# A change to a kernel

A Trainium2 kernel in raw Bass. Each change is traced through the code before it is run; then its result is given, and at the end why.

## The inputs

From the reference program:

~~~python
kernel_name = 'mk_decoder_preln_d1_seqx_r2_07b9dd'
~~~

The reference program's inputs, by name, type and shape:

~~~text
x: float32 [2, 2048, 512]
ctx_1024: float32 [2, 154, 512]
L0_attn_w_qkv: float32 [512, 1536]
L0_attn_proj_matrix: float32 [16, 32, 128]
L0_attn_w_out: float32 [512, 512]
L0_attn_b_out: float32 [512]
L0_xattn_Wq: float32 [512, 512]
L0_xattn_bq: float32 [512]
L0_xattn_Wk: float32 [512, 512]
L0_xattn_bk: float32 [512]
L0_xattn_Wv: float32 [512, 512]
L0_xattn_bv: float32 [512]
L0_xattn_Wo: float32 [512, 512]
L0_xattn_bo: float32 [512]
L0_ffn_router_w: float32 [512, 8]
L0_ffn_w_gate: float32 [8, 512, 256]
L0_ffn_w_up: float32 [8, 512, 256]
L0_ffn_w_down: float32 [8, 256, 512]
L0_ffn_ws_gate: float32 [512, 512]
L0_ffn_ws_up: float32 [512, 512]
L0_ffn_ws_down: float32 [512, 512]
~~~

## The kernel

This version passes the check below. Parts that the changes do not touch are left out, as marked.

~~~python
import itertools
from contextlib import ExitStack
import concourse.bass as bass
import numpy as np
from concourse import mybir
F32 = mybir.dt.float32
F32R = mybir.dt.float32r
BF16 = mybir.dt.bfloat16
ALU = mybir.AluOpType
ACT = mybir.ActivationFunctionType
AX = mybir.AxisListType
P = 128
HI, LO = 0, 1
PASSES = ((HI, HI), (HI, LO), (LO, HI))
D = 512
C = D // P
H = 16
HD = D // H
HG = P // HD
G = H // HG
F = 128
TB = 512
TT = TB // P
# ... lines 24 to 31 left out
UNIT = 2 * C * FE + FT * D
# ... lines 33 to 35 left out
def primed(ctx, nc, sems, name):
    sems.append(ctx.enter_context(nc.semaphore(name)))
    return sems[-1]
def prime(nc, pause, sems):
    with nc.Block() as block:
        @block.gpsimd
        def _(pool):
# ... lines 43 to 46 left out
def x3_slot(stage, n):
    first = UNIT + n % X3_SLOTS * X3_PART
    return stage[:, first:first + X3_PART]
# ... lines 50 to 52 left out
class Tally:
    def __init__(self, jobs, banks):
        self.pos = {key: n for n, (key, _, _) in enumerate(jobs)}
        self.jobs, self.banks, self.n = jobs, banks, len(jobs)
        self.n_act = sum(a for _, a, _ in jobs)
        self.n_dve = sum(d for _, _, d in jobs)
    def filled(self, key):
        return self.pos[key] + 1
    def act(self, key):
        return sum(a for _, a, _ in self.jobs[:self.pos[key] + 1])
    def dve(self, key):
        return sum(d for _, _, d in self.jobs[:self.pos[key] + 1])
    def bank(self, key):
        return self.pos[key] % self.banks
def constants():
    ident = np.eye(P, dtype=np.float32)
    quad = np.arange(P) // HD
    key = np.arange(P) % HD
    mask = (quad[:, None] == np.arange(HG)).astype(np.float32)
    mask_keys = mask * (key < KREM)[:, None]
    one_col = np.zeros((P, G, HD), np.float32)
# ... lines 74 to 92 left out
        "ident": ident, "small": small, "one_col": one_col.reshape(P, -1), "rem_ones": rem_ones.reshape(P, -1),
        "spread": spread.reshape(P, -1), "minus": minus.reshape(P, -1), "lower": lower.reshape(P, -1),
    }
def decoder_kernel(nc, a, out):
    NB = a["x"].shape[0]
    BLK = a["x"].shape[1] // TB
    NBLK = NB * BLK
    x_blk = a["x"].rearrange("b (k t p) d -> (b k) p t d", t=TT, p=P)
    out_bat = out.rearrange("b (n p) d -> b p n d", p=P)
    x2_dram = nc.dram_tensor("x2_scratch", [NBLK, P, TT * D], F32).ap()
    q_dram = nc.dram_tensor("q_scratch", [NBLK, 2, HD, H * TB], F32).ap()
    x1_dram = nc.dram_tensor("x1_scratch", [NBLK, P, TT * D], F32).ap()
    xq_dram = nc.dram_tensor("xq_scratch", [NBLK, P, C * TB], F32).ap()
    x3_dram = nc.dram_tensor("x3_scratch", [NBLK, P, C * TB], F32).ap()
    with ExitStack() as whole:
        ident = whole.enter_context(nc.sbuf_tensor("ident", [P, P], F32))
        half = whole.enter_context(nc.sbuf_tensor("half", [P, TT], F32))
        stage = whole.enter_context(nc.sbuf_tensor("stage", [P, 3 * C * D], F32))
        with ExitStack() as linear:
            kv_w = linear.enter_context(nc.sbuf_tensor("kv_w", [P, NB, H, HD], F32))
            ks_w = linear.enter_context(nc.sbuf_tensor("ks_w", [P, NB, H, HD], F32))
            project(nc, a, NBLK, BLK, x_blk, q_dram, ident, kv_w, ks_w, half, stage)
            attend_linear(nc, a, NBLK, BLK, x_blk, q_dram, x1_dram, xq_dram, ident, kv_w, ks_w, half, stage)
        attend_cross(nc, a, NB, BLK, x1_dram, xq_dram, x2_dram, x3_dram, ident, half, stage)
        experts(nc, a, NB, BLK, x2_dram, x3_dram, out_bat, ident, stage)
# ... lines 118 to 133 stand in the diff
            if m + 1 < NBLK:
                jobs += [(m, "V", 0), (m, "V", 1), (m + 1, "T", 0), (m, "V", 2), (m + 1, "T", 1), (m, "V", 3),
                         (m + 1, "T", 2), (m + 1, "T", 3)]
            else:
                jobs += [(m, "V", t) for t in range(TT)]
        return jobs
    def length(key):
# ... lines 141 to 150 stand in the diff
                pieces.append((key, ns[0], ns[-1] + 1))
# ... lines 152 to 159 stand in the diff
    JOBS += [(1, "KV"), (1, "KS")]
    POS = {key: n for n, key in enumerate(JOBS)}
    ACT_AT, DVE_AT, n_act, n_dve = {}, {}, 0, 0
    for key in JOBS:
        n_act += key[1] in ("T", "Q", "K", "V")
        n_dve += key[1] != "V"
        ACT_AT[key], DVE_AT[key] = n_act, n_dve
    with ExitStack() as ctx:
        def sb(name, shape, dt=F32):
            return ctx.enter_context(nc.sbuf_tensor("pr_" + name, shape, dt))
        def sem(name):
            return ctx.enter_context(nc.semaphore("pr_" + name))
        w = sb("w", [P, 2, 3, C, D], F32R)
        f_w = sb("f_w", [3 * HD, H, F], F32R)
        x = sb("x", [P, TT, D])
        xt = sb("xt", [P, 2, C, TB], F32R)
        kq = sb("kq", [P, 2, C, TB], F32R)
        k3 = sb("k3", [3 * HD, H, TB], F32R)
        v = sb("v", [P, 2, TT, D])
        kp = sb("kp", [P, KP_SLOTS, HG * F])
        stats = sb("stats", [P, TT, 6])
        mv = sb("mv", [P, TT, 2])
        rstd = sb("rstd", [P, TT])
        pause = sb("pause", [P, 1])
        ones = sb("ones", [P, 2])
        kv_sum = sb("kv_sum", [P, G * F])
# ... lines 186 to 192 stand in the diff
        zero_set = sem("zero_set")
        w_hi, w_lo, f_hi, f_lo = sem("w_hi"), sem("w_lo"), sem("f_hi"), sem("f_lo")
        filled, act_read, dve_read = sem("filled"), sem("act_read"), sem("dve_read")
        kp_full, relu_set, e_set, kp_set = sem("kp_full"), sem("relu_set"), sem("e_set"), sem("kp_set")
        stats_set, aggr_set, var_set = sem("stats_set"), sem("aggr_set"), sem("var_set")
        rstd_set, xn_set = sem("rstd_set"), sem("xn_set")
# ... lines 199 to 204 stand in the diff
        with nc.Block() as block:
            @block.sync
            def _(sp):
                def load_x(m):
                    if m:
                        sp.wait_ge(filled, POS[(m - 1, "T", TT - 1)] + 1)
                    sp.dma_start(x[:], x_blk[m]).then_inc(x_in, 16)
                def queries_out(m, part):
                    sp.wait_ge(dve_read, DVE_AT[(m, "Q", 2 * part + 1)])
                    groups = slice(2 * part, 2 * part + 2)
                    for s in (HI, LO):
                        for j in range(HG):
                            sp.dma_start(q_dram[m, s].rearrange("d (g j t) -> d g j t", g=G, j=HG)[:, groups, j],
                                         kq[j * HD:(j + 1) * HD, s, groups].bitcast(F32)).then_inc(q_out[part], 16)
# ... lines 219 to 225 stand in the diff
                            sp.dma_start(k3[r * HD:(r + 1) * HD].rearrange("p (g j) t -> p g j t", j=HG)[:, groups, j]
                                         .bitcast(F32),
                                         kq[j * HD:(j + 1) * HD, s, groups].bitcast(F32)).then_inc(k3_in[part], 16)
                load_x(0)
                sp.dma_start(ident[:], a["ident"]).then_inc(const_in, 16)
                w_src = a["w_qkv"].rearrange("(c p) (n d) -> p c n d", p=P, n=3)
                for n in range(3):
                    sp.dma_start(staged(stage, n), w_src[:, :, n]).then_inc(w_in[n], 16)
                sp.dma_start(kp[0:3 * HD, 0:G].rearrange("p a f -> p (a f)"), a["features3"]).then_inc(f_in, 16)
# ... lines 235 to 243 stand in the diff
                        sp.dma_start(staged(stage, 1), a["w_out"].rearrange("(c p) n -> p c n", p=P)).then_inc(next_in, 16)
# ... lines 245 to 251 stand in the diff
            @block.gpsimd
            def _(pool):
                nc.gpsimd.memset(half[:], -0.5).then_inc(const_set, 1)
                nc.gpsimd.memset(ones[:], 1.0).then_inc(const_set, 1)
                nc.gpsimd.memset(ks_sum[:], 0.0).then_inc(zero_set, 1)
                nc.gpsimd.memset(ks_w[:], 0.0).then_inc(zero_set, 1)
                def reciprocal_std(m):
                    pool.wait_ge(var_set, m + 1)
                    nc.gpsimd.tensor_tensor(rstd[:], mv[:, :, 1], half[:], ALU.pow).then_inc(rstd_set, 1)
                pool.wait_ge(const_set, 1)
                reciprocal_std(0)
                reciprocal_std(1)
                pool.wait_ge(zero_set, 1)
                for i in range(NBLK):
                    for n in range(STEPS):
                        step = STEPS * i + n
                        pool.wait_ge(kp_set, step + 1)
                        if n // TT == 0 and step >= STEPS or n % TT:
# ... lines 270 to 276 stand in the diff
                def split_w(n):
                    act.wait_ge(w_in[n], 16)
                    nc.scalar.copy(w[:, HI, n], staged(stage, n)).then_inc(w_hi, 1)
                def take(key):
                    m, kind, n = key
                    act.wait_ge(filled, POS[key] + 1)
                    if kind == "T":
                        nc.scalar.copy(xt[:, HI, :, n * P:(n + 1) * P],
                                       bank_of(key)[:].rearrange("p (c n) -> p c n", c=C)).then_inc(act_read, 1)
                    elif kind == "V":
                        if m >= 2:
                            act.wait_ge(kv_step, STEPS * (m - 1))
# ... lines 289 to 297 stand in the diff
                    take((0, "T", t))
                split_w(1)
                split_w(2)
# ... lines 301 to 308 stand in the diff
                                act.wait_ge(ks_step, step - KP_SLOTS + 1)
                            elif step == 0:
                                act.wait_ge(f_lo, 1)
                            act.wait_ge(kp_full, step + 1)
                            nc.scalar.activation(slot(step), pk[step % KP_BANKS][:], ACT.Relu, scale=-1.0)\
# ... lines 314 to 320 stand in the diff
            def _(dve):
                def split_w(n):
                    dve.wait_ge(w_hi, n + 1)
                    nc.vector.tensor_tensor(w[:, LO, n], staged(stage, n), w[:, HI, n].bitcast(F32),
                                            ALU.subtract).then_inc(w_lo, 1)
                def tile_stats(m, t):
                    if t == 0:
                        dve.wait_ge(x_in, 16 * (m + 1))
                    nc.vector.bn_stats(stats[:, t], x[:, t]).then_inc(stats_set, 1)
                def variance(m):
                    dve.wait_ge(stats_set, TT * (m + 1))
                    nc.vector.tensor_copy(pause[:], half[:, 0:1])
                    for t in range(TT):
                        nc.vector.bn_aggr(mv[:, t], stats[:, t]).then_inc(aggr_set, 1)
                    dve.wait_ge(aggr_set, TT * (m + 1))
                    nc.vector.tensor_scalar(mv[:, :, 1], mv[:, :, 1], EPS, None, ALU.add).then_inc(var_set, 1)
                def norm(m, t):
                    dve.wait_ge(rstd_set, m + 1)
                    nc.vector.tensor_scalar(x[:, t], x[:, t], mv[:, t, 0:1], rstd[:, t:t + 1],
                                            ALU.subtract, ALU.mult).then_inc(xn_set, 1)
                def take(key):
                    kind, n = key[1:]
                    dve.wait_ge(act_read, ACT_AT[key])
                    if kind == "T":
                        part = slice(n * P, (n + 1) * P)
                        nc.vector.tensor_tensor(xt[:, LO, :, part], bank_of(key)[:].rearrange("p (c n) -> p c n", c=C),
                                                xt[:, HI, :, part].bitcast(F32), ALU.subtract).then_inc(dve_read, 1)
                    else:
                        nc.vector.tensor_tensor(kq[:, LO, n], bank_of(key)[:], kq[:, HI, n].bitcast(F32),
                                                ALU.subtract).then_inc(dve_read, 1)
                def take_kv(b):
# ... lines 352 to 358 stand in the diff
                        .then_inc(dve_read, 1)
                def ks_out(b):
                    if b == 0:
                        dve.wait_ge(zero_set, 2)
                    dve.wait_ge(filled, POS[(b, "KS")] + 1)
                    flat = ks_w[:, b].rearrange("p h d -> p (h d)")
                    for j in range(HG):
                        last = nc.vector.tensor_copy(flat[:, j * HD:(H - HG + j) * HD + G:HG * HD + 1],
                                                     bank_of((b, "KS"))[:, 2 * j:2 * (H - HG + j) + 1:2 * HG])
                        last.then_inc(*((dve_read, 1) if j == HG - 1 else (sums_set, 1)))
                dve.wait_ge(const_set, 1)
                for t in range(TT):
                    tile_stats(0, t)
                variance(0)
                for t in range(TT):
                    norm(0, t)
                split_w(0)
                for t in range(TT):
                    take((0, "T", t))
                split_w(1)
                split_w(2)
                dve.wait_ge(f_hi, 1)
                low_rows = slice(2 * HD, 3 * HD)
# ... lines 382 to 410 stand in the diff
            @block.tensor
            def _(pe):
                def bank_free(key):
                    n = POS[key] - BANKS
                    if n >= 0 and JOBS[n][1] == "V":
                        pe.wait_ge(act_read, ACT_AT[JOBS[n]])
                    elif n >= 0:
                        pe.wait_ge(dve_read, DVE_AT[JOBS[n]])
                def piece(key, lo, hi):
                    kind = key[1]
                    if lo == 0:
                        bank_free(key)
                        ready(key)
                    out = bank_of(key)
                    for n in range(lo, hi):
                        if kind == "T":
                            m, t = key[0], key[2]
                            mm = nc.tensor.transpose(out[:, n * P:(n + 1) * P], x[:, t, n * P:(n + 1) * P], ident[:])
                        elif kind == "KV":
                            mm = nc.tensor.transpose(out[:, n * P:(n + 1) * P], kv_sum[:, n * P:(n + 1) * P], ident[:])
                        elif kind == "KS":
                            mm = nc.tensor.matmul(out[:, 2 * n:2 * n + 2], ks_sum[:, key[0], n * F:(n + 1) * F], ones[:],
                                                  start=True, stop=True, skip_group_check=True)
                        else:
                            c, (s, m) = n // 3, PASSES[n % 3]
                            g = key[2]
                            cols = slice(g * P, (g + 1) * P)
                            if kind == "V":
                                mm = nc.tensor.matmul(out[:], xt[:, s, c, cols], w[:, m, 2, c], start=(n == 0),
                                                      stop=(n == MM - 1))
                            else:
                                mm = nc.tensor.matmul(out[:], w[:, s, "QK".index(kind), c, cols], xt[:, m, c],
                                                      start=(n == 0), stop=(n == MM - 1))
                    if hi == length(key):
                        mm.then_inc(filled, 1)
                def ready(key):
                    m, kind = key[:2]
                    if kind == "T":
                        pe.wait_ge(xn_set, TT * m + key[2] + 1)
                    elif kind == "KV":
                        pe.wait_ge(kv_taken, m + 1)
# ... lines 452 to 458 stand in the diff
                def features(i, n):
                    g, t = n // TT, n % TT
                    step = STEPS * i + n
                    if t == 0 and g % 2 == 0:
                        pe.wait_ge(k3_in[g // 2], 16 * K3_DMAS * (i + 1))
                    if step == 0:
                        pe.wait_ge(f_lo, 1)
                    if step >= KP_BANKS:
                        pe.wait_ge(kp_set, step - KP_BANKS + 1)
                    for j in range(HG):
                        mm = nc.tensor.matmul(pk[step % KP_BANKS][:, j * F:(j + 1) * F],
# ... lines 470 to 485 stand in the diff
                pe.wait_ge(const_in, 16)
# ... lines 487 to 501 stand in the diff
def attend_linear(nc, a, NBLK, BLK, x_blk, q_dram, x1_dram, xq_dram, ident, kv_w, ks_w, half, stage):
    qp_pair = lambda n: [("QP", 2 * n), ("QP", 2 * n + 1)]
    JOBS = (qp_pair(0) + [("O", 0)] + qp_pair(1) + [("O", 1)] + qp_pair(2)
            + [("O", 2)] + qp_pair(3) + [("T", 0), ("O", 3)] + qp_pair(4) + [("T", 1)] + qp_pair(5) + [("T", 2)]
            + qp_pair(6) + [("T", 3)] + qp_pair(7) + [("XQ", 0), ("XQ", 1), ("XQ", 2)]
            + [("R", g) for g in range(G)] + [("XQ", 3)])
    POS = {key: n for n, key in enumerate(JOBS)}
    LAST_POS = {key: n for n, key in enumerate(j for j in JOBS if j[0] not in ("QP", "R"))}
    NJ, BANKS, QSLOTS, ESLOTS = len(JOBS), 4, 8, 4
    FIRST = H + G
    assert NJ % BANKS == 0 and FIRST % BANKS == 0
    with ExitStack() as ctx:
        def sb(name, shape, dt=F32):
            return ctx.enter_context(nc.sbuf_tensor("li_" + name, shape, dt))
        def sem(name):
            return primed(ctx, nc, sems, "li_" + name)
        sems = []
        f_w = sb("f_w", [3 * HD, H, F], F32R)
        wo = sb("wo", [P, 2, C, D], F32R)
        wq = sb("wq", [P, 2, C, D], F32R)
        spread_raw = sb("spread_raw", [P, G, P])
        spread = sb("spread", [P, G, P], F32R)
        rec = sb("rec", [P, 2, TB], F32R)
        bias = sb("bias", [P, D])
        bq = sb("bq", [P, C])
        x = sb("x", [P, TT, D])
        q3 = sb("q3", [3 * HD, H, TB], F32R)
# ... lines 529 to 540 left out
        bank = [ctx.enter_context(nc.psum_tensor(f"li_bank{n}", [P, 512], F32)) for n in range(BANKS)]
        p_num = [ctx.enter_context(nc.psum_tensor(f"li_p_num{n}", [P, 512], F32)) for n in range(2)]
        p_den = ctx.enter_context(nc.psum_tensor("li_p_den", [P, 512], F32))
# ... lines 544 to 553 left out
        f_raw = stage[0:3 * HD, 0:H * F].rearrange("p (h f) -> p h f", h=H)
        def pos(turn):
            return LAST_POS if isinstance(turn, int) and turn == NBLK - 1 else POS
        def job(turn, key):
            return FIRST + NJ * turn + pos(turn)[key]
        def bank_of(turn, key):
            return bank[pos(turn)[key] % BANKS]
# ... lines 561 to 564 left out
        def bank_ahead(block, key):
            return bank[key[1] % BANKS] if is_first(block) else bank_of(block - 1, key)
        def turns(engine, body):
            for b in range(NBLK // BLK):
                with engine.Fori(0, BLK - 1) as k:
                    body(k + BLK * b, b, True)
                body(BLK * b + BLK - 1, b + 1, b + 1 < NBLK // BLK)
        with nc.Block() as block:
            @block.sync
            def _(sp):
                def load_q(i):
                    for r, part in enumerate((HI, LO, HI)):
                        sp.dma_start(q3[r * HD:(r + 1) * HD].bitcast(F32).rearrange("p h t -> p (h t)"),
                                     q_dram[i, part]).then_inc(q_in, 16)
                for g in range(G):
                    for r, part in enumerate((HI, LO, HI)):
                        cols = slice(g * HG * TB, (g + 1) * HG * TB)
                        sp.dma_start(q3[r * HD:(r + 1) * HD].bitcast(F32).rearrange("p h t -> p (h t)")[:, cols],
                                     q_dram[0, part][:, cols]).then_inc(q0_in[g], 16)
# ... lines 584 to 604 left out
                with sp.Fori(0, NBLK - 2) as i:
                    turn(i, 2)
                turn(NBLK - 2, 1)
                turn(NBLK - 1, 0)
                sp.wait_ge(next_in, 1 + 48)
                sp.wait_ge(x1_out, 1 + 16 * NBLK)
                sp.wait_ge(xq_out, 1 + 16 * NBLK)
            @block.gpsimd
            def _(pool):
                pool.wait_ge(const_in, 1 + 48)
                rows = bias[:].rearrange("p (o d) -> p o d", o=1).broadcast_to([P, TT, D])
                with pool.Fori(0, NBLK) as i:
# ... lines 617 to 623 left out
            def _(act):
                def heads(i, lo, hi):
                    for h in range(lo, hi + 1):
                        if h < hi:
# ... lines 628 to 630 left out
                        if h > lo:
# ... lines 632 to 683 left out
            def _(dve):
                def heads(i, b, lo, hi):
                    for h in range(lo, hi):
# ... lines 687 to 724 left out
                def norm(i, t):
                    dve.wait_ge(rstd_set, 2 + TT * i + t)
                    if t >= 2:
                        dve.wait_ge(filled, 2 + job(i, ("T", t - 2)))
                    nc.vector.tensor_scalar(xn[:, t % 2], x[:, t], mv[:, t, 0:1], rstd[:, t:t + 1],
                                            ALU.subtract, ALU.mult).then_inc(xn_set, 1)
                def turned(i, t):
                    part = slice(t * P, (t + 1) * P)
                    dve.wait_ge(turn_hi, 2 + TT * i + t)
                    nc.vector.tensor_tensor(u_ln[:, LO, :, part], bank_of(i, ("T", t))[:].rearrange("p (c n) -> p c n", c=C),
                                            u_ln[:, HI, :, part].bitcast(F32), ALU.subtract).then_inc(dve_read, 1)
                def turn(i, b, more):
# ... lines 737 to 743 left out
                    norm(i, 0)
                    next_heads(2)
                    add_out(i, 2)
                    norm(i, 1)
# ... lines 748 to 750 left out
                    norm(i, 2)
                    next_heads(4)
                    turned(i, 1)
                    norm(i, 3)
# ... lines 755 to 769 left out
                lo_rows = slice(2 * HD, 3 * HD)
# ... lines 771 to 786 left out
            def _(pe):
                def bank_free(n):
                    if not (isinstance(n, int) and n < BANKS):
                        pe.wait_ge(dve_read, 2 + n - BANKS)
# ... lines 791 to 795 left out
                def heads(i, lo, hi):
                    if lo == 0 and not is_first(i):
                        pe.wait_ge(q_in, 1 + 48 * i)
                    for h in range(lo, hi):
# ... lines 800 to 804 left out
                def attend_group(i, b, g):
# ... lines 806 to 811 left out
                    def dens():
                        for j in range(HG):
                            mm = nc.tensor.matmul(p_den[j * HD:(j + 1) * HD, :], ks_w[:, b, HG * g + j], slot(j),
                                                  start=(g == 0), stop=(g == G - 1), skip_group_check=True)
                        mm.then_inc(heads_used, 1)
                    def nums():
                        for j in range(HG):
                            mm = nc.tensor.matmul(p_num[g % 2][j * HD:(j + 1) * HD, :], kv_w[:, b, HG * g + j], slot(j),
# ... lines 820 to 892 left out
def attend_cross(nc, a, NB, BLK, x1_dram, xq_dram, x2_dram, x3_dram, ident, half, stage):
# ... lines 894 to 897 left out
    JOBS = mx_jobs(0) + [(0, "MT")]
# ... lines 899 to 904 left out
    NJ, BANKS, SBANKS = len(JOBS), 3, 2
    EARLY = 3
    assert NJ % BANKS == 0 and BLK * NS % SBANKS == 0
    with ExitStack() as ctx:
        def sb(name, shape, dt=F32):
            return ctx.enter_context(nc.sbuf_tensor("cr_" + name, shape, dt))
        def sem(name):
            return primed(ctx, nc, sems, "cr_" + name)
# ... lines 913 to 916 left out
        v_rem = sb("v_rem", [P, G, HG, HD])
        one_col = sb("one_col", [P, G, HD])
# ... lines 919 to 942 left out
        bank = [ctx.enter_context(nc.psum_tensor(f"cr_bank{n}", [P, 512], F32)) for n in range(BANKS)]
        s_bank = [ctx.enter_context(nc.psum_tensor(f"cr_s_bank{n}", [P, 512], F32)) for n in range(SBANKS)]
        p_num = [ctx.enter_context(nc.psum_tensor(f"cr_p_num{n}", [P, 512], F32)) for n in range(2)]
        p_den = ctx.enter_context(nc.psum_tensor("cr_p_den", [P, 512], F32))
        w_hi, w_lo, const_in, late_in, zero_set = sem("w_hi"), sem("w_lo"), sem("const_in"), sem("late_in"), sem("zero_set")
        next_in = sem("next_in")
        cast_in = ctx.enter_context(nc.semaphore("cr_cast_in"))
# ... lines 950 to 968 left out
        def bank_of(k, *what):
            return bank[POS[(k, *what)] % BANKS]
        with nc.Block() as block:
            @block.sync
            def _(sp):
                def load_context(b):
                    sp.dma_start(ctx_t[:], a["ctxT"][b].rearrange("(c p) n -> p c n", p=P)).then_inc(ctx_in, 16)
                def batch(b, more):
# ... lines 977 to 981 left out
                    for k in range(BLK):
# ... lines 983 to 990 left out
                        if k == 2 and not more:
                            sp.wait_ge(ctx_mm, 1 + (G + 2) * NB)
                            sp.dma_start(stage[:, 0:UNIT], a["units"][0]).then_inc(next_in, 16)
# ... lines 994 to 1007 left out
                with sp.Fori(0, NB - 1) as b:
                    batch(b, True)
                batch(NB - 1, False)
                sp.wait_ge(next_in, 1 + 16 * (1 + X3_SLOTS))
                sp.wait_ge(x2_out, 1 + 16 * NB * BLK)
                sp.wait_ge(x3_out, 1 + 16 * NB * BLK)
            @block.gpsimd
            def _(pool):
# ... lines 1016 to 1020 left out
                with pool.Fori(0, NB * BLK) as i:
# ... lines 1022 to 1028 left out
            def _(act):
                nc.scalar.copy(wo[:, HI], wo_raw).then_inc(w_hi, 1)
                act.wait_ge(const_in, 1 + 48)
                with act.Fori(0, NB) as b:
# ... lines 1033 to 1050 left out
                    for k in range(BLK):
                        for n in range(NS):
# ... lines 1053 to 1055 left out
                            nc.scalar.activation(ring[:, n % SLOTS], s_bank[n % SBANKS][:], ACT.Exp,
                                                 scale=float(HD) ** -0.5).then_inc(s_read, 1)
# ... lines 1058 to 1066 left out
            def _(dve):
# ... lines 1068 to 1072 left out
                with dve.Fori(0, NB) as b:
# ... lines 1074 to 1078 left out
                    for g in range(G + 1):
                        if g < G:
# ... lines 1081 to 1083 left out
                            for lo, cols in ((0, slice(0, P)), (HG * P, slice(P, P + KPAD))):
# ... lines 1085 to 1087 left out
                                nc.vector.tensor_tensor(tmp[:, g % 2, lo:lo + HG * n].rearrange("p (j k) -> p j k", j=HG),
# ... lines 1089 to 1099 left out
                    rows = small[:, HG:2 * HG].rearrange("p (j o) -> p j o", o=1).broadcast_to([P, HG, HD])
# ... lines 1101 to 1137 left out
                    def norm(k, t):
                        dve.wait_ge(rstd_set, 2 + (TT * BLK * b + TT * k + t))
                        if t >= 2:
                            dve.wait_ge(filled, 2 + job(b, k, "T", t - 2))
                        nc.vector.tensor_scalar(xn[:, t % 2], x[:, t], mv[:, t, 0:1], rstd[:, t:t + 1],
                                                ALU.subtract, ALU.mult).then_inc(xn_set, 1)
# ... lines 1144 to 1158 left out
                    for k in range(BLK):
# ... lines 1160 to 1182 left out
                        norm(k, 0)
                        add_out(k, 2)
                        norm(k, 1)
                        turned(k, 0)
                        add_out(k, 3)
                        norm(k, 2)
                        turned(k, 1)
                        norm(k, 3)
# ... lines 1191 to 1195 left out
            def _(pe):
                with pe.Fori(0, NB) as b:
# ... lines 1198 to 1207 left out
                    for out, lo in ((bank[2], 0), (s_bank[0], P + KPAD)):
                        for c in range(C):
                            mm = nc.tensor.matmul(out[:], ctx_t[:, c, lo:lo + P], wv[:, c], start=(c == 0),
# ... lines 1211 to 1216 left out
                    def bank_free(k, *what):
                        n = POS[(k, *what)]
                        if n >= BANKS:
                            pe.wait_ge(dve_read, 2 + (NJ * b + n - BANKS))
                    def maxima(k, n):
                        q = xq[k % 2][:].rearrange("p s (g n) -> p s g n", g=G)
                        t, unit = n // SU, n % SU
                        part = slice(t * P, (t + 1) * P)
# ... lines 1225 to 1227 left out
                        if unit < G:
                            mm = nc.tensor.matmul(bank_of(k, "MX", t, unit)[:], q[:, HI, unit, part],
                                                  k_w[:, HI, unit, 0:HG * P], start=True, stop=True)
                        else:
                            for g in range(G):
                                mm = nc.tensor.matmul(bank_of(k, "MX", t, G)[:, g * P:(g + 1) * P], q[:, HI, g, part],
# ... lines 1234 to 1261 left out
                    def attend_group(k, g):
# ... lines 1263 to 1265 left out
                        def dens():
                            if g == 0:
                                pe.wait_ge(den_set, 1 + (b * BLK + k))
                            for j in range(HG):
                                nc.tensor.matmul(p_den[j * HD:(j + 1) * HD, :], one_col[:, g], slot[j], start=(g == 0),
# ... lines 1271 to 1273 left out
                        def nums():
                            pe.wait_ge(num_taken, n if k or g >= 2 else 1 + G * BLK * b)
                            for j in range(HG):
                                h = HG * g + j
                                nc.tensor.matmul(p_num[g % 2][j * HD:(j + 1) * HD, :], v_w[:, h * HD:(h + 1) * HD],
# ... lines 1279 to 1308 left out
                    for k in range(BLK):
                        i = b * BLK + k
                        more = k + 1 < BLK
                        first = EARLY if k else 0
                        for n in range(NS):
                            if n >= first:
                                unit(k, n)
                                if more:
                                    share = lambda m: NS * (m - first) // (NS - first)
# ... lines 1318 to 1322 left out
                        def spread_out(g, half, last):
# ... lines 1324 to 1326 left out
                            if last:
                                mm.then_inc(filled, 1)
                        pe.wait_ge(rec_set, 2 + 2 * i)
                        for g in range(BANKS):
# ... lines 1331 to 1333 left out
                        for g in range(BANKS):
                            spread_out(g, 1, True)
                        for g in range(BANKS, G):
# ... lines 1337 to 1354 left out
def experts(nc, a, NB, BLK, x2_dram, x3_dram, out_bat, ident, stage):
    NT = BLK * TT
    WG, WU, WD = 0, C * FE, 2 * C * FE
    with ExitStack() as ctx:
        def sb(name, shape, dt=F32):
            return ctx.enter_context(nc.sbuf_tensor("ex_" + name, shape, dt))
        def sem(name):
            return primed(ctx, nc, sems, "ex_" + name)
# ... lines 1363 to 1381 left out
        pg = [ctx.enter_context(nc.psum_tensor(f"ex_pg{n}", [P, 512], F32)) for n in range(2 * FT)]
        pd = [ctx.enter_context(nc.psum_tensor(f"ex_pd{n}", [P, 512], F32)) for n in range(4)]
# ... lines 1384 to 1396 left out
        STEPS = 2 * BLK
        HALF = X3_PART
        NX = BLK * C * TB // HALF
        lg = [(s_g, h)[k // FT][0:E, k % FT] for k in range(BLK)]
        with nc.Block() as block:
            @block.sync
            def _(sp):
# ... lines 1404 to 1418 left out
                for b in range(NB):
                    with sp.Fori(0, UNITS) as e:
                        sp.wait_ge(w_lo, 1 + e + (b * UNITS + 1))
                        sp.dma_start(w_raw, a["units"][e + 1]).then_inc(w_in, 16)
                    more = b + 1 < NB
# ... lines 1424 to 1426 left out
                    for k in range(BLK):
                        sp.wait_ge(d_taken, 1 + TT * (PAIRS * STEPS * (b + 1) - BLK + k + 1))
# ... lines 1429 to 1437 left out
                for k in range(BLK):
                    sp.wait_ge(out_done[k], 1 + 16 * NB)
            @block.gpsimd
            def _(pool):
                nc.gpsimd.memset(share[:], 1.0).then_inc(share_set, 1)
            @block.scalar
            def _(act):
                for b in range(NB):
                    if b:
                        act.wait_ge(gu_full, 1 + 2 * FT * STEPS * PAIRS * b)
                    for n in range(NX):
                        k, part = n // 2, n % 2
# ... lines 1450 to 1452 left out
                        nc.scalar.copy(x3[:, HI, k, part * HALF:(part + 1) * HALF], x3_slot(stage, m)).then_inc(x3_hi, 1)
# ... lines 1454 to 1460 left out
                    with act.Fori(0, PAIRS) as p:
                        q = p + b * PAIRS
                        for s in range(STEPS):
                            step = q * STEPS + s
# ... lines 1465 to 1478 left out
            def _(dve):
# ... lines 1480 to 1483 left out
                def take_logits(b, k):
                    if b:
                        dve.wait_ge(ht_lo, 1 + FT * STEPS * PAIRS * b)
# ... lines 1487 to 1525 left out
                for b in range(NB):
                    for n in range(NX):
                        k, part = n // 2, slice((n % 2) * HALF, (n % 2 + 1) * HALF)
                        dve.wait_ge(x3_hi, 1 + NX * b + n + 1)
                        nc.vector.tensor_tensor(x3[:, LO, k, part], x3_slot(stage, NX * b + n),
                                                x3[:, HI, k, part].bitcast(F32), ALU.subtract).then_inc(x3_lo, 1)
# ... lines 1532 to 1542 left out
                    with dve.Fori(0, PAIRS) as p:
                        q = p + b * PAIRS
                        for s in range(STEPS):
                            step = q * STEPS + s
# ... lines 1547 to 1561 left out
                        add_down(b, p * 2, q * STEPS + (STEPS - 1), STEPS - 1)
            @block.tensor
            def _(pe):
                pe.wait_ge(r_lo, 2)
                def router(b):
                    for k in range(BLK):
                        pe.wait_ge(x3_lo, 1 + NX * b + 2 * k + 2)
                        if b:
                            pe.wait_ge(h_set, 1 + FT * STEPS * PAIRS * b)
# ... lines 1571 to 1578 left out
                    if b:
                        pe.wait_ge(d_taken, 1 + PAIRS * STEPS * TT * b)
# ... lines 1581 to 1613 left out
                for b in range(NB):
                    router(b)
                    pe.wait_ge(lt_taken, 1 + b + 1)
                    with pe.Fori(0, PAIRS) as p:
                        q = p + b * PAIRS
                        for s in range(STEPS):
                            if s % BLK == 0:
                                pe.wait_ge(w_lo, 1 + q * 2 + (s // BLK + 1))
                            gate_up(s, q * STEPS + s)
                            if s:
                                down(s - 1, q * STEPS + (s - 1))
                        down(STEPS - 1, q * STEPS + (STEPS - 1))
def kernel(**inputs):
# ... lines 1627 to 1630 left out
    features = np.zeros((P, G, HG, F), np.float32)
    for h in range(H):
        g, j = h // HG, h % HG
        features[j * HD:(j + 1) * HD, g, j] = proj[h]
    ctx = f["ctx_1024"].transpose(0, 2, 1)
    rest = np.concatenate([ctx[:, :, P:], np.repeat(ctx[:, :, -1:], KPAD - KREM, 2)], 2)
    ctx_t = np.concatenate([ctx[:, :, :P], rest, rest, rest, rest, rest], 2)
# ... lines 1638 to 1642 left out
    units = [np.concatenate([chunks(g), chunks(u), chunks(d)], 1) for g, u, d in zip(gates, ups, downs)]
    router = np.zeros((D, P), np.float32)
    router[:, :E] = f["ffn_router_w"]
    arrays = {
        "x": f["x"], "w_qkv": f["attn_w_qkv"], "features": features.reshape(P, -1),
        "features3": np.concatenate([proj.transpose(1, 0, 2).reshape(HD, -1)] * 3, 0), "w_out": f["attn_w_out"],
# ... lines 1649 to 1652 left out
        "router": router, "units": np.stack(units + units[:1]),
# ... lines 1654 to 1657 left out
    aps = {k[3:]: nc.dram_tensor(k, v.shape, mybir.dt.from_np(v.dtype), kind="ExternalInput").ap()
           for k, v in arrays.items()}
    out = nc.dram_tensor("out", f["x"].shape, F32, kind="ExternalOutput").ap()
# ... lines 1661 to 1663 left out
~~~

## The check

Each version is built for the chip and then run in the instruction-level simulator with its race detector on. The run must end, and the outputs must be finite and agree with the reference within bounds. A version can fail by a data race, a semaphore race, a deadlock, NaN or inf, wrong values, a read of memory that it has not written, or a refusal by the build. The simulator fills memory that was never written with NaN and refuses most reads of bytes that still belong to an earlier tile. The race detector takes semaphore waits and drains, with what follows from them, as order. Queue order serves between TensorE's matmuls and transposes, except in the row-tile case below; on another engine it does not order a compute instruction's write after an earlier compute instruction's read, whatever the distance. It also counts as data races, when nothing orders them, two engines on one PSUM bank and 32-partition quadrant, reads included; two matmuls from different row tiles of one tiling mode into one bank and quadrant; and two Pool instructions in which different Q7 cores both read or both write the same 16 partitions, the cores being counted from each operand's start partition. A wait on an engine's compute instruction covers its earlier compute instructions. Most reads of SBUF or PSUM bytes last written under another tensor's name are refused, padding included.

## Change 1, to the kernel above

~~~diff
--- before.py
+++ after.py
@@ -118,16 +118,17 @@
 def project(nc, a, NBLK, BLK, x_blk, q_dram, ident, kv_w, ks_w, half, stage):
     NB = NBLK // BLK
     STEPS = G * TT
-    LAG = 2
-    KP_SLOTS, KP_BANKS, BANKS = 5, 3, 3
+    LAST = NBLK - 1
+    KP_SLOTS, KP_BANKS, BANKS = 6, 4, 3
     MM = C * len(PASSES)
     PARTS = 2
     K3_DMAS, Q_DMAS = 3 * HG, 2 * HG
     KV_BODY = BLK
     def body_jobs(i):
         m, jobs = i + 1, []
+        if m <= LAST + 1:
+            jobs += [(m if m < LAST else LAST, "Q", g) for g in range(G)] if m != LAST else []
         if m < NBLK:
-            jobs += [(m, "Q", g) for g in range(G)]
             if i == KV_BODY:
                 jobs += [(0, "KV"), (0, "KS")]
             jobs += [(m, "K", g) for g in range(G)]
@@ -141,10 +142,9 @@
         return {"T": TT, "KV": G, "KS": H}.get(key[1], MM)
     def plan(i):
         units = [(key, n) for key in body_jobs(i) for n in range(length(key))]
-        last = STEPS - 1
         steps = []
-        for s in range(STEPS):
-            part = units[len(units) * s // last:len(units) * (s + 1) // last] if s < last else []
+        for g in range(G):
+            part = units[len(units) * g // G:len(units) * (g + 1) // G]
             pieces = []
             for key, group in itertools.groupby(part, lambda unit: unit[0]):
                 ns = [n for _, n in group]
@@ -152,8 +152,8 @@
             steps.append(pieces)
         return steps
     PLANS = {i: plan(i) for i in range(-1, NBLK)}
-    def ends(i, n):
-        return [key for key, _, hi in PLANS[i][n] if hi == length(key)]
+    def ends(i, g):
+        return [key for key, _, hi in PLANS[i][g] if hi == length(key)]
     JOBS = [(0, "T", t) for t in range(TT)]
     for i in range(-1, NBLK):
         JOBS += body_jobs(i)
@@ -186,7 +186,7 @@
         ks_sum = sb("ks_sum", [P, NB, H * F])
         pj = [ctx.enter_context(nc.psum_tensor(f"pr_pj{n}", [P, 512], F32)) for n in range(BANKS)]
         pk = [ctx.enter_context(nc.psum_tensor(f"pr_pk{n}", [P, 512], F32)) for n in range(KP_BANKS)]
-        p_kv = [ctx.enter_context(nc.psum_tensor(f"pr_p_kv{b}", [P, 512], F32)) for b in range(NB)]
+        p_kv = ctx.enter_context(nc.psum_tensor("pr_p_kv", [P, 512], F32))
         w_in, x_in = [sem(f"w_in{n}") for n in range(3)], sem("x_in")
         q_out, k3_in = [sem(f"q_out{n}") for n in range(PARTS)], [sem(f"k3_in{n}") for n in range(PARTS)]
         f_in, next_in, const_in, const_set = sem("f_in"), sem("next_in"), sem("const_in"), sem("const_set")
@@ -199,6 +199,8 @@
         kv_step, ks_step, kv_taken, sums_set = sem("kv_step"), sem("ks_step"), sem("kv_taken"), sem("sums_set")
         def bank_of(key):
             return pj[POS[key] % BANKS]
+        q_before_k = lambda m: m + 1 if m < LAST else m
+        k_before_q = lambda m: m if m < LAST else m + 1
         def slot(n):
             return kp[:, n % KP_SLOTS]
         f_raw = kp[0:3 * HD, 0:G].rearrange("p a (j f) -> p (a j) f", f=F)
@@ -219,7 +221,7 @@
                 def keys_out(m, part):
                     sp.wait_ge(dve_read, DVE_AT[(m, "K", 2 * part + 1)])
                     if m:
-                        sp.wait_ge(kp_full, STEPS * (m - 1) + (part + 1) * STEPS // PARTS)
+                        sp.wait_ge(kp_full, STEPS * (m - 1) + TT * (2 * part + 2))
                     groups = slice(2 * part, 2 * part + 2)
                     for r, s in enumerate((HI, LO, HI)):
                         for j in range(HG):
@@ -235,9 +237,10 @@
                 load_x(1)
                 for i in range(-1, NBLK - 1):
                     m = i + 1
-                    for part in range(PARTS):
+                    for part in range(PARTS if m < LAST else 0):
                         queries_out(m, part)
                     keys_out(m, 0)
+                    keys_out(m, 1)
                     if i == 0:
                         sp.wait_ge(w_lo, 3)
                         sp.dma_start(stage[0:3 * HD, 0:H * F], a["features3"]).then_inc(next_in, 16)
@@ -245,7 +248,8 @@
                         sp.dma_start(staged(stage, 2), a["WqT"].rearrange("(c p) n -> p c n", p=P)).then_inc(next_in, 16)
                     if m + 2 < NBLK:
                         load_x(m + 2)
-                    keys_out(m, 1)
+                for part in range(PARTS):
+                    queries_out(LAST, part)
                 for part in range(PARTS):
                     sp.wait_ge(q_out[part], 16 * Q_DMAS * NBLK)
                 sp.wait_ge(next_in, 48)
@@ -270,7 +274,7 @@
                             pool.wait_ge(ks_step, step)
                         part = ks_sum[:, i // BLK, n // TT * HG * F:(n // TT + 1) * HG * F]
                         nc.gpsimd.tensor_tensor(part, part, slot(step), ALU.add).then_inc(ks_step, 1)
-                        if n == 6 and i + 2 < NBLK:
+                        if n == 2 * TT - 1 and i + 2 < NBLK:
                             reciprocal_std(i + 2)
             @block.scalar
             def _(act):
@@ -289,9 +293,9 @@
                         nc.scalar.copy(v[:, m % 2, n], bank_of(key)[:]).then_inc(act_read, 1)
                     else:
                         if kind == "Q" and m:
-                            act.wait_ge(k3_in[n // 2], 16 * K3_DMAS * m)
+                            act.wait_ge(k3_in[n // 2], 16 * K3_DMAS * k_before_q(m))
                         if kind == "K":
-                            act.wait_ge(q_out[n // 2], 16 * Q_DMAS * (m + 1))
+                            act.wait_ge(q_out[n // 2], 16 * Q_DMAS * q_before_k(m))
                         nc.scalar.copy(kq[:, HI, n], bank_of(key)[:]).then_inc(act_read, 1)
                 split_w(0)
                 for t in range(TT):
@@ -301,8 +305,8 @@
                 act.wait_ge(f_in, 16)
                 nc.scalar.copy(f_w[:], f_raw).then_inc(f_hi, 1)
                 for i in range(-1, NBLK):
-                    for n in range(STEPS):
-                        if i >= 0:
+                    for g in range(G):
+                        for n in range(TT * g, TT * g + TT) if i >= 0 else ():
                             step = STEPS * i + n
                             if step >= KP_SLOTS:
                                 act.wait_ge(kv_step, step - KP_SLOTS + 1)
@@ -314,7 +318,7 @@
                                 .then_inc(relu_set, 1)
                             act.wait_ge(relu_set, step + 1)
                             nc.scalar.activation(slot(step), slot(step), ACT.Exp, scale=-1.0).then_inc(e_set, 1)
-                        for key in ends(i, n):
+                        for key in ends(i, g):
                             if key[1] in ("T", "Q", "K", "V"):
                                 take(key)
             @block.vector
@@ -352,7 +356,7 @@
                     dve.wait_ge(kv_step, STEPS * BLK * (b + 1))
                     if b:
                         dve.wait_ge(filled, POS[(b - 1, "KV")] + 1)
-                    nc.vector.tensor_copy(kv_sum[:], p_kv[b][:]).then_inc(kv_taken, 1)
+                    nc.vector.tensor_copy(kv_sum[:], p_kv[:]).then_inc(kv_taken, 1)
                 def kv_out(b):
                     dve.wait_ge(filled, POS[(b, "KV")] + 1)
                     nc.vector.tensor_copy(kv_w[:, b].rearrange("p h d -> p (h d)"), bank_of((b, "KV"))[:])\
@@ -382,29 +386,28 @@
                 nc.vector.tensor_tensor(f_w[low_rows], f_raw[low_rows], f_w[low_rows].bitcast(F32), ALU.subtract)\
                     .then_inc(f_lo, 1)
                 for i in range(-1, NBLK):
-                    for n in range(STEPS):
-                        if i >= 0:
+                    if i == KV_BODY:
+                        take_kv(0)
+                    for g in range(G):
+                        for n in range(TT * g, TT * g + TT) if i >= 0 else ():
                             step = STEPS * i + n
                             dve.wait_ge(e_set, step + 1)
                             nc.vector.scalar_tensor_tensor(slot(step), pk[step % KP_BANKS][:], 0.0, slot(step),
                                                            ALU.max, ALU.add).then_inc(kp_set, 1)
-                        for key in ends(i, n):
+                        if g == 2 and i + 2 < NBLK:
+                            for t in range(TT):
+                                norm(i + 2, t)
+                        for key in ends(i, g):
                             if key[1] == "KV":
                                 kv_out(key[0])
                             elif key[1] == "KS":
                                 ks_out(key[0])
                             elif key[1] != "V":
                                 take(key)
-                        if i == KV_BODY and n == LAG:
-                            take_kv(0)
-                        if i + 2 < NBLK:
-                            if 3 <= n <= 6:
-                                tile_stats(i + 2, n - 3)
-                            if n == 6:
-                                variance(i + 2)
-                            if 8 <= n <= 9:
-                                norm(i + 2, 2 * n - 16)
-                                norm(i + 2, 2 * n - 15)
+                        if g == 1 and i + 2 < NBLK:
+                            for t in range(TT):
+                                tile_stats(i + 2, t)
+                            variance(i + 2)
                 take_kv(1)
                 kv_out(1)
                 ks_out(1)
@@ -452,7 +455,7 @@
                     elif kind == "KS":
                         pe.wait_ge(ks_step, STEPS * BLK * (m + 1))
                     else:
-                        if kind == "Q" and key[2] == 0:
+                        if kind == ("Q" if m < LAST else "K") and key[2] == 0:
                             pe.wait_ge(dve_read, DVE_AT[(m, "T", TT - 1)])
                         if m == 0 and key[2] == 0:
                             pe.wait_ge(w_lo, "QKV".index(kind) + 1)
@@ -470,16 +473,18 @@
                                               k3[:, g * HG + j, t * P:(t + 1) * P], f_w[:, g * HG + j], start=True,
                                               stop=True, skip_group_check=True)
                     mm.then_inc(kp_full, 1)
-                def kv(step):
-                    i, n = step // STEPS, step % STEPS
+                def kv(i, n):
                     g, t = n // TT, n % TT
+                    step = STEPS * i + n
                     pe.wait_ge(kp_set, step + 1)
                     if g == 0:
                         pe.wait_ge(act_read, ACT_AT[(i, "V", t)])
                     first, last = i % BLK == 0 and n == 0, i % BLK == BLK - 1 and t == TT - 1
+                    if first and i:
+                        pe.wait_ge(kv_taken, i // BLK)
                     for j in range(HG):
                         h = g * HG + j
-                        mm = nc.tensor.matmul(p_kv[i // BLK][j * HD:(j + 1) * HD, g * F:(g + 1) * F],
+                        mm = nc.tensor.matmul(p_kv[j * HD:(j + 1) * HD, g * F:(g + 1) * F],
                                               v[:, i % 2, t, h * HD:(h + 1) * HD], slot(step)[:, j * F:(j + 1) * F],
                                               start=first, stop=last, skip_group_check=True)
                     mm.then_inc(kv_step, 1)
@@ -487,15 +492,13 @@
                 for t in range(TT):
                     piece((0, "T", t), 0, TT)
                 for i in range(-1, NBLK):
-                    for n in range(STEPS):
-                        if i >= 0:
-                            features(i, n)
-                        for key, lo, hi in PLANS[i][n]:
+                    for g in range(G):
+                        for t in range(TT if i >= 0 else 0):
+                            features(i, TT * g + t)
+                        for key, lo, hi in PLANS[i][g]:
                             piece(key, lo, hi)
-                        if i >= 0 and STEPS * i + n >= LAG:
-                            kv(STEPS * i + n - LAG)
-                for step in range(STEPS * NBLK - LAG, STEPS * NBLK):
-                    kv(step)
+                        for t in range(TT if i >= 0 else 0):
+                            kv(i, TT * g + t)
                 pe.wait_ge(const_set, 2)
                 for key in ((1, "KV"), (1, "KS")):
                     piece(key, 0, length(key))
~~~

### Trace

1. Hunks in order.
- Constants: LAST added; KP_SLOTS 5→6, KP_BANKS 3→4; LAG gone. `body_jobs` takes (LAST,"Q") out of body LAST-1 and puts it in body NBLK-1.
- `plan`/`ends`: four groups per body instead of 16 steps.
- PSUM: p_kv is one bank, pk has four.
- `q_before_k`, `k_before_q` added.
- SP: `keys_out` limit rewritten; `keys_out(m, 1)` placed before `load_x`; Q of LAST sent after the loop.
- Pool: reciprocal after n == 2*TT-1.
- ACT: kq waits use the new counts; loop by group.
- DVE: p_kv copy; `take_kv(0)` at the start of body KV_BODY; norm at g == 2, stats at g == 1.
- PE: `ready` uses K for LAST; kv waits on kv_taken; order within a group is features, pieces, kv.

2. Space. PSUM: 3 + 4 + 1 = 8 banks. SBUF bytes per partition: ident 512, half 16, stage 24576, kv_w 4096, ks_w 4096 give 33296. w 49152, f_w 8192, x 8192, xt 16384, kq 16384, k3 32768 and v 16384 bring it to 180752. kp 6·2048 = 12288, stats 96, mv 32, rstd 16, pause 4, ones 8, kv_sum 2048 and ks_sum 16384 make 211628. The Trainium skill's SBUF page leaves about 208 KiB. About 1,200 bytes remain, and rounding the few tiny tensors to 32 bytes costs under 100. It fits.

3. Plan for a full body: Q 48, K 48, V and T interleaved 64, total 160 units, 40 per group. T0 begins at unit 120, so every T is in group 3. With KV and KS (20 more) groups are 45 units, and T0 starts at 140 against group 3's start of 135. Does T wait on a norm that comes after it in DVE's dependencies? `norm(i + 2, t)` runs at g == 2 before that group's takes, and T comes only at g == 3. No cycle.

4. Do features, kv and slots lock up? Step 4g+3 needs `kp_set` of step 4g-1, which DVE reaches in group g-1 before its takes. ACT's slot for step 4g+3 waits kv_step ≥ 4g-2, that is, step 4g-3 consumed. PE issues that kv at the end of group g-1. Middle case, step 11: kv_step ≥ 6 and ks_step ≥ 6, both reached in group 1. Pool stops after step 7 for var_set, which DVE gives at the end of g == 1; DVE's norm in g == 2 then gets rstd_set. Group 2's slots need at most ks_step 6. No cycle.

5. Statistics buffers. bn_aggr writes mv after the earlier norm read it; `dve.wait_ge(stats_set, TT * (m + 1))` is a wait on later DVE instructions and so covers the norm. rstd is rewritten by Pool after `pool.wait_ge(var_set, m + 1)`, again later than the norm. `load_x` still waits on filled of the last T. Closed.

6. p_kv. Batch 0 ends with kv_step 16·BLK; `take_kv(0)` waits for it at the start of body BLK and reads the bank. PE's first kv of batch 1 waits `kv_taken` ≥ 1. The engines are not on the bank together. At n == 0 the four j write four quadrants with start=True, which clears each quadrant's bits; g > 0 columns then overwrite on clear bits, as the skill's PSUM page describes. v[m % 2] is rewritten only after kv_step ≥ 16(m-1). Closed.

7. kq ownership for ordinary m. The order is Q(m), K(m), Q(m+1). ACT writes Q(m) after k3_in ≥ 16·K3_DMAS·m, so K(m-1) has been copied out. It writes K(m) after q_out ≥ 16·Q_DMAS·(m+1), so Q(m) is out. Good.

8. kq ownership at the end. The order becomes Q(LAST-1), K(LAST-1), K(LAST), Q(LAST). Q(LAST) waits k3_in for m+1 = NBLK counts, correct. K(LAST) waits q_out ≥ 16·Q_DMAS·LAST, which covers only the Q stores through LAST-1. The previous readers of kq are now the `keys_out(LAST-1)` DMAs. What orders those before ACT's `nc.scalar.copy(kq[:, HI, n], ...)`?

9. One possible closer is PE's `pe.wait_ge(k3_in[g // 2], 16 * K3_DMAS * (i + 1))` in features of body i = LAST-1, whose value is exactly LAST counts. At g == 0 it waits k3_in[0] ahead of the pieces, and ACT's take waits filled of a later PE instruction. So K0 and K1 of LAST are ordered after part 0's DMAs.

10. For n = 2, 3 the DMAs are part 1, counted in k3_in[1]. That wait comes in features at g == 2, t == 0. Body LAST-1 holds K 48 + V 48 = 96 units, 24 per group: group 0 is K0, K1; group 1 is K2, K3; group 2 is V0, V1. BLK is at least 3, since the cross kernel has a `k == 2` branch, so LAST-1 is not KV_BODY and no KV units enter. PE thus issues K2, K3 before reaching the k3_in[1] wait, and ACT takes them at the end of g == 1, before its group-2 steps.

11. Could another chain carry it? ACT's waits up to there: kp_full for steps 0 to 7 of the body (features g 0 and 1, with only the k3_in[0] wait), kv_step and ks_step for older steps, relu_set, filled, q_out[0], q_out[1]. DVE waits on e_set and act_read. The last k3_in[1] wait on PE was in body LAST-2 at LAST-1 counts, one short. SP waits on no k3_in before this. SP issued part 1's copies after the Q stores on the same queue, but the skill's DMA page says completion is not FIFO per issuing engine, and q_out[1] counts other DMAs. A completion of part 0 or of a later x load says nothing about part 1 either.

12. So `kq[j * HD:(j + 1) * HD, s, groups]` for groups 2 and 3 is read by the twelve part-1 DMAs of block LAST-1, while ACT writes HI 2 and 3 and DVE writes LO 2 and 3 with nothing ordering them. Before the change Q(LAST) stood between the two, and its k3_in[n // 2] wait supplied the order.

13. Remaining places: the final SP Q stores wait DVE_AT of Q(LAST), and q_out totals still reach NBLK counts. `keys_out(LAST, 1)` waits kp_full ≥ 16·LAST, so it does not disturb PE's k3_in[1] wait. xt keeps LAST's data, as no T follows. These close.

14. Weighing: no hang or build refusal was found, though SBUF is tight. The missing order on kq is structural and holds on every schedule; the copies may finish in time in practice, so values could well be right. The race detector is expected to report ACT's K2 write of block LAST against the outstanding key copies of block LAST-1.

Verdict before the run: it fails with a data race (chance of passing: 6 in 100).

### Result

The version failed with a data race.

~~~text
RaceCondition: Single-core race (core 0)
WRITE(pr_kq) without proper synchronization with prior op READ(pr_kq) that updates pr_k3_in1 to 1296, but this WRITE only waited on pr_k3_in1 >= 1152. The prior op is SDMA packets on HWDGE queue of SP (qSPDynamicHW) engines 0,1,2,3,4,5,6,7,8,9,10,11,12,13,14,15 (#292 on engine 0).
Prior Instruction I-392 :  SP DMACopy out=[dt.float32@pr_k3_set+528384:[[8192, 32], [2048, 2], [1, 512]]] in=[dt.float32@pr_kq_set+1024:[[4096, 32], [512, 2], [1, 512]]] queue=qSPDynamicHW mode=Copy oob_is_err=True cce_op=AluOpType.bypass single_packet=False ant_dge_precooked=False  update:S[pr_k3_in1]+=16
Current Instruction I-1763 : ACT TensorCopy wait:S[pr_q_out1]>=896 out=[dt.float32r@pr_kq_set+1024:[[4096, 128], [1, 512]]] in=[dt.float32@pr_pj0_set:[[512, 128], [1, 512]]]  update:S[pr_act_read]++1
~~~

## Trying a fix

Step 12 found it: I-392 raises `pr_k3_in1` to 1296 = 6·192 + 9·16, so it is a part-1 key copy of block 6. ACT's K2 of block 7 waited `pr_q_out1` ≥ 896 and only 1152 there. ACT needs 1344, 16·K3_DMAS·LAST.

~~~diff
--- before.py
+++ after.py
@@ -297,4 +297,6 @@
                         if kind == "K":
                             act.wait_ge(q_out[n // 2], 16 * Q_DMAS * q_before_k(m))
+                            if m == LAST:
+                                act.wait_ge(k3_in[n // 2], 16 * K3_DMAS * m)
                         nc.scalar.copy(kq[:, HI, n], bank_of(key)[:]).then_inc(act_read, 1)
                 split_w(0)
~~~

The full count orders ACT's HI copies after the key DMAs, and DVE's LO writes follow through `act_read`. The DMAs of block LAST-1 need only its K takes and the features of body LAST-2, so no cycle forms. The next increments need K of LAST taken, hence follow the wait. No space changes. What remains is a fault in the last body or in left-out lines that the early stop hid; the printed counts there close. Chance of passing: 88 in 100.

The patched version passed the check.

The run confirms that the count of LAST closes the race on `kq` and that the patched version, not run on a chip, adds no deadlock. The patch cures the fault and keeps the new job order. For n = 0, 1 the added wait repeats order that PE already gave; for n = 2, 3 ACT's copies of K(LAST) no longer overlap the part-1 copies. The same wait on PE before K2 would also serve.

## Why change 1 failed

A writer of a shared buffer has to be ordered after its latest readers. The message reports a write of `kq` without that order; the Trainium skill's DMA page says only the full completion count shows that the data has landed. In the earlier kernel, Q of the last block came between the two K jobs, and its `k3_in` wait gave the order. A chip could copy block 7's keys into block 6's `k3`, timing permitting; not run.

The trace in hindsight. The forecast was right. Steps 8 to 12 decided it, and the message confirms step 11's "one short". One clause of step 11 is too strong: within one ring a later packet's write comes after an earlier packet's read, so a later x load that completed on the same rings would show that part 1 had read `kq`. It changes nothing here, since `if m + 2 < NBLK:` issues no x load after part 1 of block LAST-1. The value of BLK was only bounded in step 10 through the `k == 2` branch; the message's 896 gives LAST = 7, so LAST - 1 = 6. The result settles step 2's tight space sum, since the build went through. The patched version, which keeps the rest, shows that the doubts over cycles, p_kv and the statistics close under the check.

To carry over. When a reordering makes a different job the next writer of a shared buffer, list the buffer's latest readers for each part and check that the writer is ordered after them, by its own wait or by a chain that leads to it; a wait kept from the old order may count an earlier reader.
